# A change to a kernel

A Trainium2 kernel in raw Bass. Each change is traced through the code before it is run; then its result is given, and at the end why.

## The kernel

This version passes the check below. Parts that the changes do not touch are left out, as marked.

~~~python
from contextlib import ExitStack
import concourse.bass as bass
from concourse import mybir
F32 = mybir.dt.float32
F32R = mybir.dt.float32r
I32 = mybir.dt.int32
ALU = mybir.AluOpType
ACT = mybir.ActivationFunctionType
AX_X = mybir.AxisListType.X
P = 128
TOK = 512
SB = TOK // P
EPS = 1e-5
def minlstm_gated_moe_kernel(
    nc, x, w_zf, b_zf, w_hf, b_hf, w_zs, b_zs, w_hs, b_hs, w_g, b_g, w_s1, w_s2, w_e1, w_e2, w_r, out
):
    _, S, D = x.shape
    DF = w_zf.shape[1]
    F = w_s1.shape[1]
    NE = w_r.shape[1]
    NT = S // TOK
    NB = S // P
    K = D // P
    KF = F // P
    assert 2 * DF == D and K == 4 and SB == 4 and KF == 2 and NT % 2 == 0 and S % TOK == 0
    Q = 32
    NQ = P // Q
    G = TOK // Q
    assert D == NQ * P and K == NQ
    NPJ = 6
    PU = 4 * K + KF
# ... lines 32 to 34 left out
    x_v = x.rearrange("a (b p) d -> p (a b) d", p=P)
    out_v = out.rearrange("a (b p) d -> p (a b) d", p=P)
    x_quad = x.rearrange("a (b r) (q j) -> q r (a b) j", r=Q, q=NQ)
    out_quad = out.rearrange("a (b r) (q j) -> q r (a b) j", r=Q, q=NQ)
    ctx = ExitStack()
    with ctx:
        def sb(name, shape, dt=F32):
            return ctx.enter_context(nc.sbuf_tensor(name, shape, dt))
        def sem(name):
            return ctx.enter_context(nc.semaphore(name))
        wz_hi, wz_lo = sb("wz_hi", [P, K, D], F32R), sb("wz_lo", [P, K, D], F32R)
        wh_hi, wh_lo = sb("wh_hi", [P, K, D], F32R), sb("wh_lo", [P, K, D], F32R)
        wg_hi, wg_lo = sb("wg_hi", [P, K, D], F32R), sb("wg_lo", [P, K, D], F32R)
        w1_hi, w1_lo = sb("w1_hi", [P, K, F], F32R), sb("w1_lo", [P, K, F], F32R)
        w2_hi, w2_lo = sb("w2_hi", [P, KF, D], F32R), sb("w2_lo", [P, KF, D], F32R)
# ... lines 50 to 64 stand in the diff
        a = sb("a", [P, 2, TOK])
        zh = sb("zh", [P, 2, TOK])
        h = sb("h", [P, K, TOK])
        h_hi, h_lo = sb("h_hi", [P, K, TOK], F32R), sb("h_lo", [P, K, TOK], F32R)
        gate = sb("gate", [P, K, TOK])
        relu = sb("relu", [P, KF, TOK])
# ... lines 71 to 76 stand in the diff
        fb_relu_out = relu[:, 0, 0:F]
        w1_in = fb_hid
        bias = sb("bias", [P, 3 * K])
        bias_rows, bias_cols = sb("bias_rows", [Q, 2, Q]), sb("bias_cols", [Q, 2 * Q])
        neg_bz = sb("neg_bz", [P, K])
        ident = sb("ident", [P, P])
# ... lines 83 to 88 left out
        fb_gap, fb_is_one = sb("fb_gap", [P, SB]), sb("fb_is_one", [P, SB])
        fb_prob = sb("fb_prob", [P, SB, NE])
        flag = sb("flag", [1, 1], I32)
# ... lines 92 to 100 stand in the diff
        ident_zeroed, ident_ready, const_ready = sem("ident_zeroed"), sem("ident_ready"), sem("const_ready")
# ... lines 102 to 108 stand in the diff
        products_done = sem("products_done")
        z_a_ready, zh_ready, scan_done = sem("z_a_ready"), sem("zh_ready"), sem("scan_done")
        h_hi_ready, h_lo_ready = sem("h_hi_ready"), sem("h_lo_ready")
        relu_ready, hid_ready = sem("relu_ready"), sem("hid_ready")
# ... lines 113 to 118 stand in the diff
        OUT = [12, 14, 16, 17]
        FFN1_DONE = FFN1 + KF
        def pj_bank(u):
            return pj[u % NPJ]
        def reached(eng, semaphore, value):
            if not (isinstance(value, int) and value <= 0):
                eng.wait_ge(semaphore, value)
# ... lines 126 to 131 left out
        fb_loaded, fb_xn_ready, fb_turned, fb_xT_ready = (
            sem(n) for n in ("fb_loaded", "fb_xn_ready", "fb_turned", "fb_xT_ready"))
        fb_w_loaded, fb_hid_done, fb_relu, fb_hid_ready = (
            sem(n) for n in ("fb_w_loaded", "fb_hid_done", "fb_relu", "fb_hid_ready"))
        fb_hid_turned, fb_hidT_ready, fb_y_done, fb_y_added = (
            sem(n) for n in ("fb_hid_turned", "fb_hidT_ready", "fb_y_done", "fb_y_added"))
        fb_routed, fb_route = sem("fb_routed"), sem("fb_route")
# ... lines 139 to 204 stand in the diff
                        sp.wait_ge(fb_y_done, (t * NE + e) * SB + 1)
                        sp.dma_start(fb_w1, w_e1[bass.ds(e, 1), :, :].rearrange("a (k p) f -> p (a k) f", p=P)).then_inc(fb_w_loaded, 16)
# ... lines 207 to 213 stand in the diff
            pool.memset(minus_half[:, :], -0.5).then_inc(const_ready, 1)
            pool.memset(ones[:, :], 1.0).then_inc(const_ready, 1)
            pool.wait_ge(ident_zeroed, 1)
            pool.affine_select(out=ident[:, :], in_=ident[:, :], compare_op=ALU.not_equal, fill=1.0,
# ... lines 218 to 220 left out
            for part, b, row in ((0, b_zf, 0), (0, b_zs, 8), (0, b_hf, 16), (0, b_hs, 24), (1, b_g, 0)):
                n = b.shape[0] // Q
                pool.dma_start(bias_rows[row:row + n, part, :], b.rearrange("(n c) -> n c", c=Q)).then_inc(bias_loaded, 16)
# ... lines 224 to 296 stand in the diff
                    act.activation(relu[:, f, :], pj_bank(FFN1 + f)[:, :], ACT.Relu).then_inc(relu_ready, 1)
                    if f == 0:
# ... lines 299 to 312 stand in the diff
            tiles(act, one_tile)
        @block.vector
        def _(dve):
            def ln_stats(t):
                reached(dve, x_loaded, 16 * t)
                reached(dve, mean_var_ready, SB * t)
                for s in range(SB):
                    dve.bn_stats(stats[:, s, :], x_tok[:, s, :]).then_inc(stats_ready, 1)
# ... lines 321 to 327 stand in the diff
                dve.wait_ge(mean_var_ready, SB * t + SB)
# ... lines 329 to 352 stand in the diff
                                  ALU.subtract).then_inc(hid_lo_ready, 1)
            def routing_bound():
                wr_i = wr_in[:, :, :].rearrange("p k (i a) -> p k i a", a=1).to_broadcast([P, K, NE, NE])
                wr_j = wr_in[:, :, :].rearrange("p k (a j) -> p k a j", a=1).to_broadcast([P, K, NE, NE])
                dve.wait_ge(w_loaded["r"], 16)
                dve.tensor_tensor(pair[:, :, :, 0:NE], wr_i, wr_j, ALU.subtract).then_inc(bound_step, 1)
# ... lines 359 to 364 left out
            def routing_flag():
# ... lines 366 to 368 left out
                dve.tensor_scalar(safe[:, :], far[:, :], SAFE_DIST, None, ALU.is_lt).then_inc(bound_step, 1)
                dve.wait_ge(bound_step, 6)
                dve.tensor_scalar(flag[:, :], safe[:, :], -1.0, 1.0, ALU.mult, ALU.add).then_inc(flag_ready, 1)
            def lo_part(t, c):
                dve.wait_ge(h_hi_ready, K * t + c + 1)
                dve.tensor_tensor(h_lo[:, c, :], h[:, c, :], h_hi[:, c, :].bitcast(F32),
# ... lines 375 to 381 stand in the diff
                    dve.scalar_tensor_tensor(zh[:, c % 2, :], pj_bank(Z_H + 2 * c + 1)[:, :], bias[:, K + c:K + c + 1],
                                             z[:, c % 2, :], ALU.add, ALU.mult).then_inc(zh_ready, 1)
                    if c:
                        lo_part(t, c - 1)
                    elif not last:
# ... lines 387 to 392 left out
                    if c == 0 and not last:
                        ln_stats_done(t + 1)
                    dve.tensor_tensor_scan(h[:, c, :], a[:, c % 2, :], zh[:, c % 2, :],
                                           0.0 if first else h[:, c, TOK - 1:TOK],
                                           ALU.mult, ALU.add).then_inc(scan_done, 1)
# ... lines 398 to 417 stand in the diff
                    if m == 0:
                        reached(dve, y_stored, 16 * NQ * t)
# ... lines 420 to 438 stand in the diff
                gated(1)
                next_x((3,), (1,))
                plus_ffn(0)
                gated(2)
# ... lines 443 to 448 left out
                gated(3)
                next_x((), (3,))
                plus_ffn(2)
                turn_y(2)
                plus_ffn(3)
# ... lines 454 to 491 stand in the diff
            with dve.If(routed > 0):
                prob_flat = fb_prob[:, :, :].rearrange("p s e -> p (s e)")
                mean_rstd_flat = mean_rstd_all[:, :, :].rearrange("p b v -> p (b v)")
                dve.sem_inc(fb_y_added, 1)
# ... lines 496 to 502 stand in the diff
                        dve.wait_ge(fb_turned, t * K + k + 1)
                        dve.tensor_copy(fb_xT[:, k, :], pj[k][:, :]).then_inc(fb_xT_ready, 1)
                    dve.wait_ge(fb_routed, t + 1)
                    dve.tensor_copy(fb_logits[:, :, :], tp[0][:, 0:SB * NE].rearrange("p (s e) -> p s e", e=NE)).then_inc(fb_route, 1)
# ... lines 507 to 535 left out
        def _(pe):
            def three(dst, pairs, hook=None):
                for i, (s_hi, s_lo, m_hi, m_lo) in enumerate(pairs):
                    if hook:
                        hook(i)
                    for j, (st, mv) in enumerate(((s_hi, m_hi), (s_lo, m_hi), (s_hi, m_lo))):
                        end = i == len(pairs) - 1 and j == 2
                        mm = pe.matmul(dst, st, mv, start=(i == 0 and j == 0), stop=end)
                return mm
# ... lines 545 to 557 stand in the diff
                            reached(pe, gate_ready, K * t - {1: 1, 3: 0}[u])
                        elif u == 6:
                            pe.wait_ge(z_a_ready, 2 * (K * t) + 2)
# ... lines 561 to 579 stand in the diff
                if last:
                    pe.wait_ge(bound_step, 4)
# ... lines 582 to 599 stand in the diff
                gate_product(1)
                pe.wait_ge(z_a_ready, 2 * (K * t + 3) + 2)
                pe.wait_ge(hid_lo_ready, KF * t + KF)
                out_product(0)
                pe.wait_ge(zh_ready, K * t + 4)
                gate_product(2)
                pe.wait_ge(hid_ready, KF * t + 1)
                out_product(1)
                pe.wait_ge(hid_ready, KF * t + 2)
                gate_product(3)
                pe.wait_ge(gate_ready, K * t + 1)
                out_product(2)
# ... lines 612 to 625 stand in the diff
            with pe.If(routed > 0):
                pe.wait_ge(sum_ready, K * NT)
                pe.sem_inc(fb_y_done, 1)
                with pe.Fori(0, NT) as t:
# ... lines 630 to 636 stand in the diff
                        for k in range(K):
                            mm = pe.matmul(tp[0][:, s * NE:(s + 1) * NE], fb_xT[:, k, s * P:(s + 1) * P], wr_in[:, k, :],
                                           start=(k == 0), stop=(k == K - 1))
                    mm.then_inc(fb_routed, 1)
                    with pe.Fori(0, NE) as e:
                        pe.wait_ge(fb_y_added, (t * NE + e) * SB + 1)
                        pe.wait_ge(fb_w_loaded, (t * NE + e + 1) * 32)
                        for s in range(SB):
                            for k in range(K):
                                mm = pe.matmul(pj[s][:, 0:F], fb_xT[:, k, s * P:(s + 1) * P], fb_w1[:, k, :],
# ... lines 647 to 649 left out
                        for f in range(KF):
                            for s in range(SB):
                                mm = pe.transpose(tp[f][:, s * P:(s + 1) * P], fb_hid[:, s, f * P:(f + 1) * P], ident[:, :])
                            mm.then_inc(fb_hid_turned, 1)
                        pe.wait_ge(fb_hidT_ready, (t * NE + e + 1) * KF)
                        for s in range(SB):
                            for f in range(KF):
                                mm = pe.matmul(pj[s][:, :], fb_hidT[:, f, s * P:(s + 1) * P], fb_w2[:, f, :],
# ... lines 658 to 681 left out
~~~

## The check

Each version is built for the chip and then run in the instruction-level simulator with its race detector on. The run must end, and the outputs must be finite and agree with the reference within bounds. A version can fail by a data race, a semaphore race, a deadlock, NaN or inf, wrong values, a read of memory that it has not written, or a refusal by the build. The simulator fills memory that was never written with NaN and refuses most reads of bytes that still belong to an earlier tile.

## Change 1, to the kernel above

~~~diff
--- before.py
+++ after.py
@@ -50,15 +50,14 @@
         wz_in, w2_in = sb("wz_in", [P, K, D])[:, :, :], sb("w2_in", [P, KF, D])[:, :, :]
         wr_in = sb("wr_in", [P, K, NE])
         x_tok = sb("x_tok", [P, SB, D])
-        x_q = sb("x_q", [P, 2, G, P])
-        xn = sb("xn", [P, G, P])
-        xn_tok = xn[:, :, :].rearrange("p (s a) b -> p s (a b)", s=SB)
+        x_q = sb("x_q", [P, G, P])
+        xn_q = sb("xn_q", [P, G, P])
+        xn_0 = xn_q[:, :, :].rearrange("p (s a) b -> p s (a b)", s=SB)
         xT = sb("xT", [P, K, TOK])
         stats = sb("stats", [P, SB, 6])
         mean_rstd = sb("mean_rstd", [P, SB, 2])
         var_eps = sb("var_eps", [P, SB])
         minus_half = sb("minus_half", [P, SB])
-        mean_rstd_q = sb("mean_rstd_q", [P, G, 2])
         mean_rstd_all = sb("mean_rstd_all", [P, NB, 2])
         xT_hi, xT_lo = sb("xT_hi", [P, K, TOK], F32R), sb("xT_lo", [P, K, TOK], F32R)
         z = sb("z", [P, 2, TOK])
@@ -71,6 +70,7 @@
         hid = sb("hid", [P, KF, TOK])
         hidT_hi, hidT_lo = sb("hidT_hi", [P, KF, TOK], F32R), sb("hidT_lo", [P, KF, TOK], F32R)
         y = sb("y", [P, G, P])
+        yT_half = sb("yT_half", [P, 2, G // 2, Q])
         wg_in = gate[:, :, :]
         wh_in = y[:, :, :].rearrange("p (k a) b -> p k (a b)", k=K)
         fb_hid = hid[:, :, :].rearrange("p a (s f) -> p (a s) f", f=F)
@@ -92,9 +92,9 @@
         pj = [ctx.enter_context(nc.psum_tensor(f"pj{i}", [P, TOK], F32)) for i in range(NPJ)]
         tp = [ctx.enter_context(nc.psum_tensor(f"tp{i}", [P, TOK], F32)) for i in range(KF)]
         x0_loaded = [sem(f"x0_loaded{s}") for s in range(SB)]
-        x_loaded, xq_loaded = sem("x_loaded"), [sem(f"xq_loaded{i}") for i in range(2)]
+        x_loaded, xn_moved, xq_loaded = sem("x_loaded"), sem("xn_moved"), sem("xq_loaded")
         bias_loaded = sem("bias_loaded")
-        W = ["zf", "hf", "zs", "hs", "w1", "g", "w2", "r"]
+        W = ["z", "h", "w1", "g", "w2", "r"]
         w_loaded = {n: sem(f"w_loaded_{n}") for n in W}
         w_hi = {n: sem(f"w_hi_{n}") for n in W}
         w_ready = {n: sem(f"w_ready_{n}") for n in W}
@@ -102,7 +102,7 @@
         neg_bz_ready = sem("neg_bz_ready")
         bias_zeroed, bias_turned, bias_spread = sem("bias_zeroed"), sem("bias_turned"), sem("bias_spread")
         stats_ready, mean_var_ready, var_eps_ready = sem("stats_ready"), sem("mean_var_ready"), sem("var_eps_ready")
-        rstd_ready, ln_kept, spread_ready = sem("rstd_ready"), sem("ln_kept"), sem("spread_ready")
+        rstd_ready, ln_kept = sem("rstd_ready"), sem("ln_kept")
         xn_ready, xT_ready, xT_hi_ready, xT_lo_ready = (
             sem(n) for n in ("xn_ready", "xT_ready", "xT_hi_ready", "xT_lo_ready"))
         hid_hi_ready, hid_lo_ready = sem("hid_hi_ready"), sem("hid_lo_ready")
@@ -113,6 +113,7 @@
         gate_ready, gated_ready = sem("gate_ready"), sem("gated_ready")
         sum_ready, y_turned, y_ready, y_stored = (
             sem(n) for n in ("sum_ready", "y_turned", "y_ready", "y_stored"))
+        out_turned, plus_x_ready = sem("out_turned"), sem("plus_x_ready")
         bound_step, dist_summed, flag_ready = sem("bound_step"), sem("dist_summed"), sem("flag_ready")
         Z_H, FFN1 = 0, 2 * K
         GATE = [10, 11, 13, 15]
@@ -139,66 +140,82 @@
         fb_w1, fb_w2 = wz_in[:, :, 0:F], w2_in[:, :, :]
         fb_xT, fb_hidT = h, zh
         fb_y = y[:, :, :].rearrange("p (s a) b -> p s (a b)", s=SB)
-        def xT_turned(t, k):
-            return pj[k + 1][:, :] if isinstance(t, int) and t == 0 else xT[:, k, :]
         def load_rows(eng, dst, w, semaphore):
             rows = w.rearrange("(q j r) f -> q r j f", q=NQ, j=K)
             for q in range(NQ):
                 eng.dma_start(dst[q * Q:(q + 1) * Q, :, :], rows[q]).then_inc(semaphore, 16)
-        def in_order(w, q):
-            return w[:, :, :].rearrange("p k (m q c) -> p k m q c", m=K, q=NQ)[:, :, :, q, :]
-        def loaded(w_in, q):
-            return w_in.rearrange("p k (q m c) -> p k m q c", m=K, q=NQ)[:, :, :, q, :]
-        FAST, SLOW, ALL = (0, 1), (2, 3), (0, 1, 2, 3)
+        def columns(w, k, m):
+            return w[:, k, m * P:(m + 1) * P]
+        def loaded(w_in, m):
+            return w_in.rearrange("p k (q m c) -> p k m q c", m=K, q=NQ)[:, :, m, :, :]
+        def chunk(w, m):
+            return w[:, :, m * P:(m + 1) * P].rearrange("p k (q c) -> p k q c", q=NQ)
+        W_IN = {"z": (wz_in, wz_hi, wz_lo), "h": (wh_in, wh_hi, wh_lo), "g": (wg_in, wg_hi, wg_lo),
+                "w2": (w2_in, w2_hi, w2_lo)}
         def feats(m):
             return slice(m * Q, (m + 1) * Q)
-        def spread(eng, copy, t):
-            eng.wait_ge(rstd_ready, t + SB)
-            reached(eng, xn_ready, G * t)
-            dst = mean_rstd_q[:, :, :].rearrange("p (s i) v -> p i s v", i=NQ)
-            for i in range(NQ):
-                for q in range(NQ):
-                    copy(dst[q * Q:(q + 1) * Q, i, :, :], mean_rstd[i * Q:(i + 1) * Q, :, :]).then_inc(spread_ready, 1)
+        def out_order(last):
+            return ((10, 11, 12, 13), tuple(range(14, 14 + 2 * K))) if last else (GATE, OUT)
         block = ctx.enter_context(nc.Block())
         @block.sync
         def _(sp):
-            def load_quad(t, parity):
+            def load_quad(t):
                 for q in range(NQ):
-                    sp.dma_start(x_q[q * Q:(q + 1) * Q, parity, :, :],
-                                 x_quad[q, :, bass.ts(t, G), :]).then_inc(xq_loaded[parity], 16)
-            for s in range(SB):
-                sp.dma_start(x_tok[:, s, :], x_v[:, s, :]).then_inc(x0_loaded[s], 16)
-            load_rows(sp, wz_in[:, :, 0:DF], w_zf, w_loaded["zf"])
-            load_rows(sp, wz_in[:, :, DF:D], w_zs, w_loaded["zs"])
-            sp.wait_ge(xn_ready, G)
-            sp.dma_start(x_tok[:, :, :], x_v[:, SB:2 * SB, :]).then_inc(x_loaded, 16)
-            load_rows(sp, w1_in, w_s1, w_loaded["w1"])
-            load_rows(sp, wg_in, w_g, w_loaded["g"])
-            sp.dma_start(w2_in, w_s2.rearrange("(k p) f -> p k f", p=P)).then_inc(w_loaded["w2"], 16)
-            sp.dma_start(wr_in[:, :, :], w_r.rearrange("(k p) e -> p k e", p=P)).then_inc(w_loaded["r"], 16)
-            load_quad(1, 1)
-            load_quad(0, 0)
+                    sp.dma_start(x_q[q * Q:(q + 1) * Q, :, :], x_quad[q, :, bass.ts(t, G), :]).then_inc(xq_loaded, 16)
+            def move_xn(t):
+                sp.wait_ge(xn_ready, SB * t + SB)
+                sp.wait_ge(xT_ready, K * t)
+                xn_by_group = xn_q[:, :, :].rearrange("p (s i) j -> p s i j", i=NQ)
+                for q in range(NQ):
+                    for i in range(NQ):
+                        sp.dma_start(xn_by_group[q * Q:(q + 1) * Q, :, i, :],
+                                     x_tok[i * Q:(i + 1) * Q, :, q * P:(q + 1) * P]).then_inc(xn_moved, 16)
             def load_tok(t):
-                sp.wait_ge(stats_ready, SB * t)
+                sp.wait_ge(xn_moved, 16 * NQ * NQ * (t - 1))
                 sp.dma_start(x_tok[:, :, :], x_v[:, bass.ts(t, SB), :]).then_inc(x_loaded, 16)
             def store(t):
                 sp.wait_ge(y_ready, K * t + K)
                 for q in range(NQ):
                     sp.dma_start(out_quad[q, :, bass.ts(t, G), :],
                                  y[q * Q:(q + 1) * Q, :, :]).then_inc(y_stored, 16)
-            with sp.Fori(0, NT // 2 - 1) as i:
-                for parity in range(2):
-                    load_tok(2 * i + parity + 2)
-                    store(2 * i + parity)
-                    load_quad(2 * i + parity + 2, parity)
+            for s in range(SB - 1):
+                sp.dma_start(x_tok[:, s, :], x_v[:, s, :]).then_inc(x0_loaded[s], 16)
+            load_rows(sp, wz_in[:, :, 0:DF], w_zf, w_loaded["z"])
+            load_rows(sp, wz_in[:, :, DF:D], w_zs, w_loaded["z"])
+            sp.dma_start(x_tok[:, SB - 1, :], x_v[:, SB - 1, :]).then_inc(x0_loaded[SB - 1], 16)
+            load_rows(sp, wh_in[:, :, 0:DF], w_hf, w_loaded["h"])
+            load_rows(sp, wh_in[:, :, DF:D], w_hs, w_loaded["h"])
+            load_rows(sp, w1_in, w_s1, w_loaded["w1"])
+            sp.wait_ge(xn_ready, SB)
+            sp.dma_start(x_tok[:, :, :], x_v[:, SB:2 * SB, :]).then_inc(x_loaded, 16)
+            load_rows(sp, wg_in, w_g, w_loaded["g"])
+            sp.dma_start(w2_in, w_s2.rearrange("(k p) f -> p k f", p=P)).then_inc(w_loaded["w2"], 16)
+            sp.dma_start(wr_in[:, :, :], w_r.rearrange("(k p) e -> p k e", p=P)).then_inc(w_loaded["r"], 16)
+            load_quad(0)
+            move_xn(1)
+            load_tok(2)
+            with sp.Fori(1, NT - 2) as t:
+                store(t - 1)
+                load_quad(t)
+                move_xn(t + 1)
+                load_tok(t + 2)
+            store(NT - 3)
+            load_quad(NT - 2)
+            move_xn(NT - 1)
             store(NT - 2)
-            store(NT - 1)
+            load_quad(NT - 1)
+            for half in range(2):
+                sp.wait_ge(y_ready, K * (NT - 1) + (half + 1) * K)
+                for q in range(2):
+                    g = slice(half * (G // 2), (half + 1) * (G // 2))
+                    sp.dma_start(out_quad[q, :, (NT - 1) * G:NT * G, :][:, g, :],
+                                 y[q * Q:(q + 1) * Q, g, :]).then_inc(y_stored, 16)
             sp.wait_ge(flag_ready, 1)
             routed = sp.value_load(flag[0:1, 0:1])
-            sp.wait_ge(y_stored, 16 * NQ * NT)
+            sp.wait_ge(y_stored, 16 * NQ * (NT + 1))
             with sp.If(routed > 0):
                 with sp.Fori(0, NT) as t:
-                    sp.wait_ge(y_stored, t * 16 + 16 * NQ * NT)
+                    sp.wait_ge(y_stored, t * 16 + 16 * NQ * (NT + 1))
                     sp.dma_start(x_tok[:, :, :], x_v[:, bass.ts(t, SB), :]).then_inc(fb_loaded, 16)
                     sp.dma_start(fb_y, out_v[:, bass.ts(t, SB), :]).then_inc(fb_loaded, 16)
                     with sp.Fori(0, NE) as e:
@@ -207,7 +224,7 @@
                         sp.dma_start(fb_w2, w_e2[bass.ds(e, 1), :, :].rearrange("a (k p) f -> p (a k) f", p=P)).then_inc(fb_w_loaded, 16)
                     sp.wait_ge(fb_y_added, (t + 1) * (NE * SB) + 1)
                     sp.dma_start(out_v[:, bass.ts(t, SB), :], fb_y).then_inc(y_stored, 16)
-                sp.wait_ge(y_stored, 16 * NQ * NT + 16 * NT)
+                sp.wait_ge(y_stored, 16 * NQ * (NT + 1) + 16 * NT)
         @block.gpsimd
         def _(pool):
             pool.memset(ident[:, :], 0.0).then_inc(ident_zeroed, 1)
@@ -224,73 +241,71 @@
             def inverse_std(t):
                 pool.wait_ge(var_eps_ready, t + SB)
                 pool.tensor_tensor(mean_rstd[:, :, 1], var_eps[:, :], minus_half[:, :], ALU.pow).then_inc(rstd_ready, 1)
-            def split_lo(n, lo, full, hi):
-                pool.wait_ge(w_hi[n], 1)
-                pool.tensor_tensor(lo, full, hi.bitcast(F32), ALU.subtract).then_inc(w_ready[n], 1)
-            def split_lo_quarters(n, lo, full, hi, quarters):
-                for i, q in enumerate(quarters):
-                    pool.wait_ge(w_hi[n], i + 1)
-                    pool.tensor_tensor(in_order(lo, q), loaded(full, q), in_order(hi, q).bitcast(F32),
-                                       ALU.subtract).then_inc(w_ready[n], 1)
             pool.wait_ge(const_ready, 2)
             for s in range(SB):
                 pool.wait_ge(var_eps_ready, s + 1)
                 pool.tensor_tensor(mean_rstd[:, s, 1:2], var_eps[:, s:s + 1], minus_half[:, s:s + 1],
                                    ALU.pow).then_inc(rstd_ready, 1)
-            split_lo_quarters("zf", wz_lo, wz_in, wz_hi, FAST)
-            split_lo_quarters("hf", wh_lo, wh_in, wh_hi, FAST)
+            pool.wait_ge(bias_turned, 1)
+            by_kind = bias_cols[:, 0:3 * K * NQ].rearrange("c (v q m) -> c v q m", v=3, q=NQ)
+            for q in range(NQ):
+                pool.tensor_copy(bias[q * Q:(q + 1) * Q, :].rearrange("c (v m) -> c v m", v=3),
+                                 by_kind[:, :, q, :]).then_inc(bias_spread, 1)
+            pool.wait_ge(bias_spread, NQ)
+            pool.tensor_scalar(neg_bz[:, :], bias[:, 0:K], -1.0, None, ALU.mult).then_inc(neg_bz_ready, 1)
             inverse_std(1)
-            split_lo("w1", w1_lo[:, :, 0:F], w1_in[:, :, :], w1_hi[:, :, 0:F])
-            split_lo_quarters("g", wg_lo, wg_in, wg_hi, ALL)
-            split_lo_quarters("w2", w2_lo, w2_in, w2_hi, ALL)
             with pool.Fori(2, NT) as t:
                 inverse_std(t)
         @block.scalar
         def _(act):
             act.preload_act_table(ACT.Sigmoid)
-            def split_hi(n, hi, full, loads):
+            def split_hi(n, m, loads=NQ):
+                full, hi, _ = W_IN[n]
                 act.wait_ge(w_loaded[n], 16 * loads)
-                act.activation(hi, full, ACT.Copy).then_inc(w_hi[n], 1)
-            def split_hi_quarters(n, hi, full, quarters, loads=NQ):
-                act.wait_ge(w_loaded[n], 16 * loads)
-                for q in quarters:
-                    act.activation(in_order(hi, q), loaded(full, q), ACT.Copy).then_inc(w_hi[n], 1)
+                act.activation(chunk(hi, m), loaded(full, m), ACT.Copy).then_inc(w_hi[n], 1)
             def xT_hi_part(t, k):
                 act.wait_ge(xT_ready, K * t + k + 1)
                 reached(act, products_done, PU * t - PU + FFN1_DONE)
-                act.activation(xT_hi[:, k, :], xT_turned(t, k), ACT.Copy).then_inc(xT_hi_ready, 1)
+                act.activation(xT_hi[:, k, :], xT[:, k, :], ACT.Copy).then_inc(xT_hi_ready, 1)
+            def x0T_hi_part(s):
+                act.wait_ge(xT_ready, s + 1)
+                act.activation(xT_hi[:, :, s * P:(s + 1) * P], pj[s + 1][:, :].rearrange("p (k r) -> p k r", k=K),
+                               ACT.Copy).then_inc(xT_hi_ready, 1)
             def hid_hi_part(t, f):
                 act.wait_ge(hid_ready, KF * t + f + 1)
                 act.activation(hidT_hi[:, f, :], hid[:, f, :], ACT.Copy).then_inc(hid_hi_ready, 1)
-            load_rows(act, wh_in[:, :, 0:DF], w_hf, w_loaded["hf"])
-            load_rows(act, wh_in[:, :, DF:D], w_hs, w_loaded["hs"])
-            split_hi_quarters("zf", wz_hi, wz_in, FAST)
-            split_hi_quarters("zs", wz_hi, wz_in, SLOW)
-            xT_hi_part(0, 0)
-            xT_hi_part(0, 1)
-            split_hi_quarters("hf", wh_hi, wh_in, FAST)
-            xT_hi_part(0, 2)
-            xT_hi_part(0, 3)
-            split_hi_quarters("hs", wh_hi, wh_in, SLOW)
+            x0T_hi_part(0)
+            x0T_hi_part(1)
+            split_hi("z", 0, loads=2 * NQ)
+            split_hi("h", 0, loads=2 * NQ)
+            x0T_hi_part(2)
+            x0T_hi_part(3)
+            split_hi("z", 1, loads=2 * NQ)
+            split_hi("h", 1, loads=2 * NQ)
             def one_tile(t, parity, last=False):
+                first = isinstance(t, int) and t == 0
+                gate_order, _ = out_order(last)
                 for c in range(K):
                     act.wait_ge(products_done, PU * t + 2 * c + 1)
                     reached(act, scan_done, K * t + c - 1)
-                    if isinstance(t, int) and t == 0 and c == 0:
+                    if first and c == 0:
                         act.wait_ge(neg_bz_ready, 1)
                     u = pj_bank(Z_H + 2 * c)
                     act.activation(z[:, c % 2, :], u[:, :], ACT.Sigmoid, bias=bias[:, c:c + 1]).then_inc(z_a_ready, 1)
                     act.activation(a[:, c % 2, :], u[:, :], ACT.Sigmoid, bias=neg_bz[:, c:c + 1], scale=-1.0).then_inc(z_a_ready, 1)
                     if c:
                         hi_part(t, c - 1)
-                    if isinstance(t, int) and t == 0 and c == 0:
-                        split_hi("w1", w1_hi[:, :, 0:F], w1_in[:, :, :], loads=NQ)
-                    if isinstance(t, int) and t == 0 and c == 1:
-                        split_hi_quarters("g", wg_hi, wg_in, ALL)
-                    if isinstance(t, int) and t == 0 and c == 2:
-                        split_hi_quarters("w2", w2_hi, w2_in, ALL, loads=1)
-                    if c == 1 and not last:
-                        spread(act, lambda out_, in_: act.activation(out_, in_, ACT.Copy), t + 1)
+                    if first and c < 2:
+                        split_hi("z", c + 2, loads=2 * NQ)
+                        split_hi("h", c + 2, loads=2 * NQ)
+                    if first and c == 2:
+                        act.wait_ge(w_loaded["w1"], 16 * NQ)
+                        for f in range(KF):
+                            cols = slice(f * P, (f + 1) * P)
+                            act.activation(w1_hi[:, :, cols], w1_in[:, :, cols], ACT.Copy).then_inc(w_hi["w1"], 1)
+                    if first and c == 3:
+                        for m in range(K):
+                            split_hi("g", m)
                 for f in range(KF):
                     act.wait_ge(products_done, PU * t + FFN1 + f + 1)
                     reached(act, hid_ready, KF * t - KF + f + 1)
@@ -299,14 +314,26 @@
                         hi_part(t, K - 1)
                 for f in range(KF):
                     hid_hi_part(t, f)
+                if first:
+                    for m in range(K):
+                        split_hi("w2", m, loads=1)
                 for m in range(K):
-                    act.wait_ge(products_done, PU * t + GATE[m] + 1)
+                    act.wait_ge(products_done, PU * t + gate_order[m] + 1)
                     if m == 0:
                         reached(act, y_turned, K * t)
+                    if first and m == 0:
+                        act.wait_ge(w_ready["g"], K)
                     act.activation(gate[:, m, :], pj_bank(GATE[m])[:, :], ACT.Sigmoid,
                                    bias=bias[:, 2 * K + m:2 * K + m + 1]).then_inc(gate_ready, 1)
                     if not last:
                         xT_hi_part(t + 1, m)
+                if last:
+                    for half in range(2):
+                        act.wait_ge(y_ready, K * t + (half + 1) * K)
+                        for q in range(2, NQ):
+                            g = slice(half * (G // 2), (half + 1) * (G // 2))
+                            act.dma_start(out_quad[q, :, (NT - 1) * G:NT * G, :][:, g, :],
+                                          y[q * Q:(q + 1) * Q, g, :]).then_inc(y_stored, 16)
             def hi_part(t, c):
                 act.wait_ge(scan_done, K * t + c + 1)
                 act.activation(h_hi[:, c, :], h[:, c, :], ACT.Copy).then_inc(h_hi_ready, 1)
@@ -321,7 +348,7 @@
             def ln_stats_done(t):
                 dve.wait_ge(stats_ready, SB * t + SB)
                 reached(dve, ln_kept, t)
-                reached(dve, spread_ready, NQ * NQ * (t - 1))
+                reached(dve, xn_ready, SB * t)
             def ln_mean_var(t):
                 for s in range(SB):
                     dve.bn_aggr(mean_rstd[:, s, :], stats[:, s, :]).then_inc(mean_var_ready, 1)
@@ -329,24 +356,49 @@
                 dve.tensor_scalar(var_eps[:, :], mean_rstd[:, :, 1], EPS, None, ALU.add).then_inc(var_eps_ready, 1)
             def keep_mean_rstd(t):
                 dve.tensor_copy(mean_rstd_all[:, bass.ts(t, SB), :], mean_rstd[:, :, :]).then_inc(ln_kept, 1)
-            def ln_apply(t, parity, groups):
-                dve.wait_ge(xq_loaded[parity], 8 * NQ * (t - parity) + 16 * NQ)
-                dve.wait_ge(spread_ready, NQ * NQ * t)
-                reached(dve, xT_ready, K * t)
-                if groups[0] == 0:
-                    keep_mean_rstd(t)
-                for g in groups:
-                    dve.tensor_scalar(xn[:, g, :], x_q[:, parity, g, :], mean_rstd_q[:, g, 0:1],
-                                      mean_rstd_q[:, g, 1:2], ALU.subtract, ALU.mult).then_inc(xn_ready, 1)
+            def ln_apply(t):
+                dve.wait_ge(rstd_ready, t + SB)
+                keep_mean_rstd(t)
+                for s in range(SB):
+                    dve.tensor_scalar(x_tok[:, s, :], x_tok[:, s, :], mean_rstd[:, s, 0:1], mean_rstd[:, s, 1:2],
+                                      ALU.subtract, ALU.mult).then_inc(xn_ready, 1)
             def turn_x(t, j):
-                dve.wait_ge(xn_ready, G * t + G)
+                dve.wait_ge(xn_moved, 16 * NQ * NQ * t)
                 reached(dve, xT_lo_ready, K * t - K + j + 1)
                 dve.transpose(xT[:, j, :].rearrange("p (g r) -> p g r", r=Q),
-                              xn[:, :, feats(j)]).then_inc(xT_ready, 1)
+                              xn_q[:, :, feats(j)]).then_inc(xT_ready, 1)
             def xT_lo_part(t, k):
                 dve.wait_ge(xT_hi_ready, K * t + k + 1)
-                dve.tensor_tensor(xT_lo[:, k, :], xT_turned(t, k), xT_hi[:, k, :].bitcast(F32),
+                dve.tensor_tensor(xT_lo[:, k, :], xT[:, k, :], xT_hi[:, k, :].bitcast(F32),
                                   ALU.subtract).then_inc(xT_lo_ready, 1)
+            def x0_stats(s):
+                dve.wait_ge(x0_loaded[s], 16)
+                dve.bn_stats(stats[:, s, :], x_tok[:, s, :]).then_inc(stats_ready, 1)
+                dve.wait_ge(stats_ready, s + 1)
+                dve.bn_aggr(mean_rstd[:, s, :], stats[:, s, :]).then_inc(mean_var_ready, 1)
+                dve.wait_ge(mean_var_ready, s + 1)
+                dve.tensor_scalar(var_eps[:, s:s + 1], mean_rstd[:, s, 1:2], EPS, None, ALU.add).then_inc(var_eps_ready, 1)
+            def x0_apply(s):
+                dve.wait_ge(rstd_ready, s + 1)
+                dve.tensor_scalar(xn_0[:, s, :].rearrange("p (k q c) -> p q k c", k=K, q=NQ),
+                                  x_tok[:, s, :].rearrange("p (q k c) -> p q k c", k=K, q=NQ),
+                                  mean_rstd[:, s, 0:1], mean_rstd[:, s, 1:2],
+                                  ALU.subtract, ALU.mult).then_inc(xn_ready, 1)
+            def x0T_lo_part(s):
+                dve.wait_ge(xT_hi_ready, s + 1)
+                tok = slice(s * P, (s + 1) * P)
+                dve.tensor_tensor(xT_lo[:, :, tok], pj[s + 1][:, :].rearrange("p (k r) -> p k r", k=K),
+                                  xT_hi[:, :, tok].bitcast(F32), ALU.subtract).then_inc(xT_lo_ready, 1)
+            def split_lo(n, m):
+                full, hi, lo = W_IN[n]
+                dve.wait_ge(w_hi[n], m + 1)
+                dve.tensor_tensor(chunk(lo, m), loaded(full, m), chunk(hi, m).bitcast(F32),
+                                  ALU.subtract).then_inc(w_ready[n], 1)
+            def split_lo_w1(f):
+                cols = slice(f * P, (f + 1) * P)
+                dve.wait_ge(w_hi["w1"], f + 1)
+                dve.tensor_tensor(w1_lo[:, :, cols], w1_in[:, :, cols], w1_hi[:, :, cols].bitcast(F32),
+                                  ALU.subtract).then_inc(w_ready["w1"], 1)
             def hid_lo_part(t, f):
                 dve.wait_ge(hid_hi_ready, KF * t + f + 1)
                 dve.tensor_tensor(hidT_lo[:, f, :], hid[:, f, :], hidT_hi[:, f, :].bitcast(F32),
@@ -375,7 +427,12 @@
                                   ALU.subtract).then_inc(h_lo_ready, 1)
             def one_tile(t, parity, last=False):
                 first = isinstance(t, int) and t == 0
+                _, out_index = out_order(last)
                 for c in range(K):
+                    if first and c < 3:
+                        split_lo("z", c + 1)
+                    if first and c == 3:
+                        split_lo_w1(0)
                     dve.wait_ge(z_a_ready, 2 * (K * t + c) + 1)
                     dve.wait_ge(products_done, PU * t + 2 * c + 2)
                     reached(dve, scan_done, K * t + c - 1)
@@ -398,20 +455,31 @@
                     if not last:
                         if c == 0:
                             ln_mean_var(t + 1)
-                        if c >= 2:
-                            ln_apply(t + 1, 1 - parity, range((c - 2) * G // 2, (c - 1) * G // 2))
+                        if c == 1:
+                            ln_apply(t + 1)
+                    if first and c < 3:
+                        split_lo("h", c + 1)
+                    if first and c == 3:
+                        split_lo_w1(1)
+                        split_lo("g", 0)
+                        split_lo("g", 1)
+                if first:
+                    dve.wait_ge(w_ready["w1"], KF)
                 for f in range(KF):
                     dve.wait_ge(relu_ready, KF * t + f + 1)
                     dve.tensor_tensor(hid[:, f, :], pj_bank(FFN1 + f)[:, :], relu[:, f, :], ALU.mult).then_inc(hid_ready, 1)
                     if f == 0:
                         lo_part(t, K - 1)
+                if first:
+                    split_lo("g", 2)
+                    split_lo("g", 3)
                 if last:
                     routing_flag()
                 def gated(m):
                     dve.wait_ge(gate_ready, K * t + m + 1)
                     dve.tensor_tensor(gate[:, m, :], gate[:, m, :], h[:, m, :], ALU.mult).then_inc(gated_ready, 1)
                 def plus_ffn(m):
-                    dve.wait_ge(products_done, PU * t + OUT[m] + 1)
+                    dve.wait_ge(products_done, PU * t + out_index[m] + 1)
                     dve.wait_ge(gated_ready, K * t + m + 1)
                     dve.tensor_tensor(gate[:, m, :], pj_bank(OUT[m])[:, :], gate[:, m, :], ALU.add).then_inc(sum_ready, 1)
                 def turn_y(m):
@@ -420,19 +488,48 @@
                     dve.wait_ge(sum_ready, K * t + m + 1)
                     dve.transpose(y[:, :, feats(m)], gate[:, m, :].rearrange("p (g r) -> p g r", r=Q)).then_inc(y_turned, 1)
                 def plus_x(m):
-                    if first and m == 0:
-                        dve.wait_ge(xq_loaded[0], 16 * NQ)
+                    if m == 0:
+                        dve.wait_ge(xq_loaded, 16 * NQ * (t + 1))
                     dve.wait_ge(y_turned, K * t + m + 1)
-                    dve.tensor_tensor(y[:, :, feats(m)], y[:, :, feats(m)], x_q[:, parity, :, feats(m)], ALU.add).then_inc(y_ready, 1)
+                    dve.tensor_tensor(y[:, :, feats(m)], y[:, :, feats(m)], x_q[:, :, feats(m)], ALU.add).then_inc(y_ready, 1)
                 def next_x(turns, split):
                     if not last:
                         for j in turns:
                             turn_x(t + 1, j)
                         for k in split:
                             xT_lo_part(t + 1, k)
+                def turn_half(m, half):
+                    g = slice(half * (G // 2), (half + 1) * (G // 2))
+                    tok = slice(half * (TOK // 2), (half + 1) * (TOK // 2))
+                    dve.wait_ge(products_done, PU * t + out_index[half * K + m] + 1)
+                    dve.transpose(yT_half[:, m % 2, :, :],
+                                  pj_bank(OUT[m])[:, tok].rearrange("p (g r) -> p g r", r=Q)).then_inc(out_turned, 1)
+                    dve.wait_ge(out_turned, half * K + m + 1)
+                    dve.tensor_tensor(y[:, g, feats(m)], y[:, g, feats(m)], yT_half[:, m % 2, :, :], ALU.add).then_inc(y_ready, 1)
+                if last:
+                    for f in range(KF):
+                        hid_lo_part(t, f)
+                    for m in range(K):
+                        gated(m)
+                        dve.wait_ge(gated_ready, K * t + m + 1)
+                        if m == 0:
+                            dve.wait_ge(y_stored, 16 * NQ * t)
+                        dve.transpose(y[:, :, feats(m)], gate[:, m, :].rearrange("p (g r) -> p g r", r=Q)).then_inc(y_turned, 1)
+                        if m == 0:
+                            dve.wait_ge(xq_loaded, 16 * NQ * (t + 1))
+                        dve.wait_ge(y_turned, K * t + m + 1)
+                        dve.tensor_tensor(y[:, :, feats(m)], y[:, :, feats(m)], x_q[:, :, feats(m)], ALU.add).then_inc(plus_x_ready, 1)
+                    dve.wait_ge(plus_x_ready, K)
+                    for half in range(2):
+                        for m in range(K):
+                            turn_half(m, half)
+                    return
                 next_x((0,), ())
                 for f in range(KF):
                     hid_lo_part(t, f)
+                if first:
+                    for m in range(K):
+                        split_lo("w2", m)
                 next_x((1,), ())
                 gated(0)
                 next_x((2,), (0,))
@@ -454,38 +551,23 @@
                 plus_x(2)
                 turn_y(3)
                 plus_x(3)
-            def split_lo_quarters(n, lo, full, hi, quarters):
-                for i, q in enumerate(quarters):
-                    dve.wait_ge(w_hi[n], i + 1)
-                    dve.tensor_tensor(in_order(lo, q), loaded(full, q), in_order(hi, q).bitcast(F32),
-                                      ALU.subtract).then_inc(w_ready[n], 1)
-            for s in range(SB):
-                dve.wait_ge(x0_loaded[s], 16)
-                dve.bn_stats(stats[:, s, :], x_tok[:, s, :]).then_inc(stats_ready, 1)
-                dve.wait_ge(stats_ready, s + 1)
-                dve.bn_aggr(mean_rstd[:, s, :], stats[:, s, :]).then_inc(mean_var_ready, 1)
-                dve.wait_ge(mean_var_ready, s + 1)
-                dve.tensor_scalar(var_eps[:, s:s + 1], mean_rstd[:, s, 1:2], EPS, None, ALU.add).then_inc(var_eps_ready, 1)
-            for s in range(SB):
-                dve.wait_ge(rstd_ready, s + 1)
-                dve.tensor_scalar(xn_tok[:, s, :].rearrange("p (k q c) -> p q k c", k=K, q=NQ),
-                                  x_tok[:, s, :].rearrange("p (q k c) -> p q k c", k=K, q=NQ),
-                                  mean_rstd[:, s, 0:1], mean_rstd[:, s, 1:2],
-                                  ALU.subtract, ALU.mult).then_inc(xn_ready, G // SB)
-            keep_mean_rstd(0)
-            split_lo_quarters("zs", wz_lo, wz_in, wz_hi, SLOW)
-            for k in range(K):
-                xT_lo_part(0, k)
-            split_lo_quarters("hs", wh_lo, wh_in, wh_hi, SLOW)
+            x0_stats(0)
+            x0_stats(1)
+            x0_apply(0)
+            x0_stats(2)
+            x0_apply(1)
+            x0T_lo_part(0)
+            x0T_lo_part(1)
+            split_lo("z", 0)
+            x0_stats(3)
+            x0_apply(2)
+            split_lo("h", 0)
+            x0_apply(3)
             dve.wait_ge(bias_loaded, 16 * 5)
             dve.transpose(bias_cols[:, :], bias_rows[:, :, :].rearrange("r a c -> r (a c)")).then_inc(bias_turned, 1)
-            dve.wait_ge(bias_turned, 1)
-            by_kind = bias_cols[:, 0:3 * K * NQ].rearrange("c (v q m) -> c v q m", v=3, q=NQ)
-            for q in range(NQ):
-                dve.tensor_copy(bias[q * Q:(q + 1) * Q, :].rearrange("c (v m) -> c v m", v=3),
-                                by_kind[:, :, q, :]).then_inc(bias_spread, 1)
-            dve.wait_ge(bias_spread, NQ)
-            dve.tensor_scalar(neg_bz[:, :], bias[:, 0:K], -1.0, None, ALU.mult).then_inc(neg_bz_ready, 1)
+            x0T_lo_part(2)
+            x0T_lo_part(3)
+            keep_mean_rstd(0)
             tiles(dve, one_tile)
             dve.wait_ge(flag_ready, 1)
             routed = dve.value_load(flag[0:1, 0:1])
@@ -496,7 +578,7 @@
                 with dve.Fori(0, NT) as t:
                     dve.wait_ge(fb_loaded, (t + 1) * 32)
                     for s in range(SB):
-                        dve.tensor_scalar(xn_tok[:, s, :], x_tok[:, s, :], mean_rstd_flat[:, bass.ds(t * (2 * SB) + 2 * s, 1)],
+                        dve.tensor_scalar(xn_0[:, s, :], x_tok[:, s, :], mean_rstd_flat[:, bass.ds(t * (2 * SB) + 2 * s, 1)],
                                           mean_rstd_flat[:, bass.ds(t * (2 * SB) + 2 * s + 1, 1)],
                                           ALU.subtract, ALU.mult).then_inc(fb_xn_ready, 1)
                     for k in range(K):
@@ -545,13 +627,13 @@
             def keep_busy(n):
                 for _ in range(n):
                     pe.transpose(tp[0][:, 0:P], ident[:, :], ident[:, :])
-            def columns(w, k, m):
-                return w[:, k, m * P:(m + 1) * P]
             def one_tile(t, parity, last=False):
                 first = isinstance(t, int) and t == 0
                 for c in range(K):
-                    for kind, (whi, wlo) in enumerate(((wz_hi, wz_lo), (wh_hi, wh_lo))):
+                    for kind, (n, whi, wlo) in enumerate((("z", wz_hi, wz_lo), ("h", wh_hi, wh_lo))):
                         u = 2 * c + kind
+                        if first and c == 0:
+                            continue
                         if u in (0, 2, 4, 5):
                             reached(pe, sum_ready, K * t - {0: 3, 2: 2, 4: 1, 5: 0}[u])
                         elif u in (1, 3):
@@ -561,19 +643,29 @@
                         else:
                             pe.wait_ge(zh_ready, K * t + 1)
                         if first:
-                            for half in "fs":
-                                pe.wait_ge(w_ready["zh"[kind] + half], 2)
+                            pe.wait_ge(w_ready[n], c + 1)
                         three(pj_bank(u)[:, :],
                               [(columns(whi, k, c), columns(wlo, k, c), xT_hi[:, k, :], xT_lo[:, k, :]) for k in range(K)],
                               (lambda k: pe.wait_ge(xT_lo_ready, K * t + k + 1)) if u == 0 else None,
                               ).then_inc(products_done, 1)
+                    if first and c == 0:
+                        for half in range(2):
+                            tok = slice(half * (TOK // 2), (half + 1) * (TOK // 2))
+                            pe.wait_ge(xT_lo_ready, 2 * half + 2)
+                            for u, n, whi, wlo in ((0, "z", wz_hi, wz_lo), (1, "h", wh_hi, wh_lo)):
+                                pe.wait_ge(w_ready[n], 1)
+                                mm = three(pj_bank(u)[:, tok],
+                                           [(columns(whi, k, 0), columns(wlo, k, 0), xT_hi[:, k, tok], xT_lo[:, k, tok])
+                                            for k in range(K)])
+                                if half:
+                                    mm.then_inc(products_done, 1)
                 for f in range(KF):
                     if f == 0:
                         pe.wait_ge(z_a_ready, 2 * (K * t + 1) + 2)
                     else:
                         pe.wait_ge(zh_ready, K * t + 2)
                     if first:
-                        pe.wait_ge(w_ready["w1"], 1)
+                        pe.wait_ge(w_ready["w1"], f + 1)
                     three(pj_bank(FFN1 + f)[:, :],
                           [(columns(w1_hi, k, f), columns(w1_lo, k, f), xT_hi[:, k, :], xT_lo[:, k, :]) for k in range(K)],
                           ).then_inc(products_done, 1)
@@ -582,18 +674,36 @@
                     pe.wait_ge(const_ready, 2)
                     pe.matmul(tp[0][0:1, 0:NE * (NE + 1)], ones[:, :], dist[:, :], start=True, stop=True).then_inc(dist_summed, 1)
                 def gate_product(m):
-                    if first and m == 0:
-                        pe.wait_ge(w_ready["g"], NQ)
+                    if first:
+                        pe.wait_ge(w_ready["g"], m + 1)
                     three(pj_bank(GATE[m])[:, :],
                           [(columns(wg_hi, k, m), columns(wg_lo, k, m), h_hi[:, k, :], h_lo[:, k, :]) for k in range(K)],
                           (lambda k: pe.wait_ge(h_lo_ready, K * t + k + 1)) if m == 0 else None,
                           ).then_inc(products_done, 1)
-                def out_product(m):
-                    if first and m == 0:
-                        pe.wait_ge(w_ready["w2"], NQ)
-                    three(pj_bank(OUT[m])[:, :],
-                          [(columns(w2_hi, f, m), columns(w2_lo, f, m), hidT_hi[:, f, :], hidT_lo[:, f, :]) for f in range(KF)],
+                def out_product(m, tok=slice(0, TOK)):
+                    if first:
+                        pe.wait_ge(w_ready["w2"], m + 1)
+                    three(pj_bank(OUT[m])[:, tok],
+                          [(columns(w2_hi, f, m), columns(w2_lo, f, m), hidT_hi[:, f, tok], hidT_lo[:, f, tok]) for f in range(KF)],
                           ).then_inc(products_done, 1)
+                if last:
+                    pe.wait_ge(z_a_ready, 2 * (K * t + 2) + 2)
+                    gate_product(0)
+                    pe.wait_ge(zh_ready, K * t + 3)
+                    gate_product(1)
+                    pe.wait_ge(zh_ready, K * t + 4)
+                    gate_product(2)
+                    pe.wait_ge(hid_ready, KF * t + 2)
+                    gate_product(3)
+                    pe.wait_ge(z_a_ready, 2 * (K * t + 3) + 2)
+                    pe.wait_ge(hid_lo_ready, KF * t + KF)
+                    for half in range(2):
+                        tok = slice(half * (TOK // 2), (half + 1) * (TOK // 2))
+                        for m in range(K):
+                            if m >= 2 and half == 0:
+                                pe.wait_ge(gate_ready, K * t + m - 1)
+                            out_product(m, tok)
+                    return
                 pe.wait_ge(z_a_ready, 2 * (K * t + 2) + 2)
                 gate_product(0)
                 pe.wait_ge(zh_ready, K * t + 3)
@@ -612,14 +722,13 @@
                 pe.wait_ge(gate_ready, K * t + 2)
                 out_product(3)
             pe.wait_ge(ident_ready, 1)
-            keep_busy(36)
+            keep_busy(28)
             for s in range(SB):
-                pe.wait_ge(xn_ready, (s + 1) * G // SB)
-                for j in range(K):
-                    mm = pe.transpose(pj[j + 1][:, s * P:(s + 1) * P], xn_tok[:, s, j * P:(j + 1) * P], ident[:, :])
-                    if s == SB - 1:
-                        mm.then_inc(xT_ready, 1)
-            keep_busy(10)
+                pe.wait_ge(xn_ready, s + 1)
+                for k in range(K):
+                    mm = pe.transpose(pj[s + 1][:, k * P:(k + 1) * P], xn_0[:, s, k * P:(k + 1) * P], ident[:, :])
+                mm.then_inc(xT_ready, 1)
+                keep_busy(6)
             tiles(pe, one_tile)
             pe.wait_ge(flag_ready, 1)
             routed = pe.value_load(flag[0:1, 0:1])
@@ -630,7 +739,7 @@
                     pe.wait_ge(fb_xn_ready, (t + 1) * SB)
                     for k in range(K):
                         for s in range(SB):
-                            mm = pe.transpose(pj[k][:, s * P:(s + 1) * P], xn_tok[:, s, k * P:(k + 1) * P], ident[:, :])
+                            mm = pe.transpose(pj[k][:, s * P:(s + 1) * P], xn_0[:, s, k * P:(k + 1) * P], ident[:, :])
                         mm.then_inc(fb_turned, 1)
                     pe.wait_ge(fb_xT_ready, (t + 1) * K)
                     for s in range(SB):
~~~

### Trace

1. The hunks in order.
- Buffers: `x_q` drops to one [P, G, P] slot. `xn` becomes `xn_q` with view `xn_0`. `mean_rstd_q` goes and `yT_half` arrives.
- Semaphores: adds `xn_moved`, `out_turned`, `plus_x_ready`; `xq_loaded` becomes single; `spread_ready` goes; the weight keys merge to z and h.
- Helpers: `chunk`, `loaded`, `W_IN`, `out_order`.
- SP: `move_xn`, new load order, peeled loop, last tile stored by halves, `y_stored` totals.
- Pool: weight splits go; bias spread and `neg_bz` arrive.
- ACT: per-chunk `split_hi`, `x0T_hi_part`, last-tile order and DMAs.
- DVE: in-place `ln_apply`, `x0_*`, `split_lo`, `turn_half`, a last-tile branch.
- PE: tile 0 c=0 in halves, last tile's output products in halves, transposes into `pj[s+1]`.

2. Is `x_tok` ordered? The tile-1 load waits `xn_ready` 4, after all four `x0_apply`. `ln_apply(1)` rewrites `x_tok` after `ln_stats_done(1)` waits `stats_ready` 8. `move_xn(1)` waits `xn_ready` 8 and `xT_ready` 4, so the PE reads of `xn_0` are over. It issues 16 DMAs, 256 counts. `load_tok(2)` waits 256*(2-1) = 256, the full total. `turn_x(1,j)` waits 256. `move_xn(2)` waits `xT_ready` 8, so all four turns have read `xn_q`. All waits are on full totals. Closed.

3. SP loop, with NT=4 as an example: before it, quad 0, move 1, tok 2. Trip t=1: store 0, quad 1, move 2, tok 3. Then store 1, quad 2, move 3, store 2, quad 3. Every tile is covered once. `load_quad(t)` follows `store(t-1)`, which waits `y_ready` 4t, so `plus_x` of t-1 has read `x_q`. `plus_x` waits 64*(t+1), which is the total. `move_xn(t+1)` needs only c==1 of tile t, so no cycle forms. S is not printed; `load_tok(2)` needs NT above 2.

4. Store total: NT-1 full stores give 64 each; the last gives 2 halves times (2 SP + 2 ACT) DMAs = 128. The sum is 64*(NT+1), matching `16 * NQ * (NT + 1)`. The last tile raises `y_ready` 4 per half, and both queues wait K*t+4 and K*t+8. Closed.

5. Tile 0 layout: `xn_0` block k holds (q,c) for feature q*128+k*32+c, the same order as `load_rows`. The transpose puts block k in `pj[s+1][:, k*P:...]`, and `x0T_hi_part` reads it as "(k r)". PE half 0 waits `xT_lo_ready` 2, so both readers of pj1 and pj2 are finished before u=1 writes pj1. Half 1 waits 4. Does the second `start=True` spoil half 0? By the Trainium skill's PSUM page, it clears bits and not data, and the half-0 group in that bank is complete. `products_done` rises only in half 1, so nobody reads pj0 or pj1 in between. Closed.

6. Start-up order on DVE and ACT: `x0T_lo_part(0)` and `(1)` need ACT's first two; `split_lo("z",0)` and `("h",0)` need the next two splits, all before ACT waits for `xT_ready` 3. `x0_apply(2)` needs `rstd_ready` 3, from stats already computed. In tile 0, `split_lo("z",2)` at c=1 needs ACT's split after c=0; `split_lo("z",3)` at c=2 needs ACT after c=1, whose `hi_part` needs scan 1, done. w1 at c=3 needs ACT c=2, whose `hi_part` needs scan 2, done. All four g chunks come at ACT c=3. w2 follows `hid_hi_part` on ACT and `hid_lo_part` on DVE. No cycle.

7. Aliases: gate over `wg_in` is closed by ACT's `w_ready["g"], K`. hid over `w1_in` is closed by `dve.wait_ge(w_ready["w1"], KF)`. y over `wh_in`: all h splits raise `w_ready`, which PE waits before products that lead to the first `turn_y`. Closed.

8. Pool now writes `bias` from `bias_cols` after `bias_turned` 1, and `neg_bz` after `bias_spread` 4. ACT waits `neg_bz_ready`; DVE reads `bias` only after `z_a_ready`, raised behind that wait. Each copy moves 32 partitions from partition 0 to 32q; the Trainium skill does not forbid differing input and output starts for a plain copy.

9. `yT_half`: may the transpose for m+2 overwrite what the add for m reads? Between them DVE waits `out_turned` for the transpose of m+1, issued after that add; VectorE is strict FIFO by the Trainium skill's PSUM page. This closes to the extent that completion follows that FIFO order.

10. Last-tile counts: gate products are indices 10 to 13, output products 14 to 17 for half 0 and 18 to 21 for half 1; `out_index[half * K + m] + 1` gives 15 to 22. Banks: gate pj4, pj5, pj1, pj3, each freed by the z_a, zh or hid wait before it. Outputs pj0, pj2, pj4, pj5; m=2 waits `gate_ready` K*t+1, m=3 K*t+2. The half-0 writes are guarded.

11. Are the half-1 writes guarded? For half 1, PE runs `out_product(m, tok)` with columns 256:512 of the same banks, and the only wait inside the loop is under `if m >= 2 and half == 0`. On DVE, `turn_half(0, 0)` waits `products_done` PU*t+15 and then runs `dve.transpose(yT_half..., pj_bank(OUT[m])[:, tok]...)` on pj0 columns 0:256. PE writes pj0 columns 256:512 as index 18. DVE's wait names index 14 only, and PE waits on neither `out_turned` nor `y_ready`.

12. Does another wait order them? DVE reaches `turn_half` after `plus_x_ready` K, with `gate_ready` K*t+4 and `xq_loaded` before it. None depends on half 1 of PE, and PE has no later wait on DVE. So the read of pj0[:, 0:256] is unordered against the write of pj0[:, 256:512]. The same holds for pj2, pj4 and pj5 with m=1, 2, 3.

13. Do disjoint columns save it? All 128 partitions are involved, hence the same quadrants. The Trainium skill's PSUM page states that a TensorE write and a VectorE read in one bank × quadrant collide even at different addresses, and that ordering must go by bank. The half-1 `start=True` also changes written-bits over the whole bank. The bytes differ, so values would be right if only bytes were compared; under the bank rule this is a conflict.

14. Weighing: the handoffs of `x_tok`, `xn_q`, `x_q`, `y` and the weights close, and the counts agree. What remains is the last tile's half-1 matmuls sharing a bank with DVE's half-0 transposes, with no ordering in either direction on any schedule. The doubt is whether the detector works by bank or by bytes. The forecast is a PSUM bank conflict in the last tile.

Verdict before the run: it fails with a data race (chance of passing: 32 in 100).

### Result

The version failed with a data race.

~~~text
PsumBankConflict: PSUM bank conflict (core 0): DVE READ(pj0) and the earlier PE WRITE(pj0) both use PSUM bank 0, partitions 0-31, and nothing orders them: the earlier instruction is PE instruction #3171 and engine DVE is only synchronized with PE instructions through #3147.
Prior Instruction I-2765 :  PE Matmult out=[dt.float32@pj0_set+256:[[512, 128], [1, 256]]] in=[dt.float32r@hidT_lo_set+768:[[1024, 128], [1, 256]], dt.float32r@w2_hi_set+512:[[1024, 128], [1, 128]]] start_tensor_calc=False stop_tensor_calc=True tile_size=(128, 128) tile_position=(0, 0)  update:S[products_done]++1
Current Instruction I-1447 : DVE StreamTranspose wait:S[products_done]>=285 out=[dt.float32@yT_half_set:[[512, 128], [1, 256]]] in=[dt.float32@pj0_set:[[512, 128], [1, 256]]]  update:S[out_turned]++1
~~~

## Trying a fix

Steps 11 to 13 found this: PE #3171 ends the half-1 product of m=0 in pj0; the half-0 transpose covers PE only through #3147. PE needs `out_turned` per bank. Separately, `sum_ready` no longer reaches the fallback's K * NT; `out_turned` 2 * K replaces that wait.

~~~diff
--- before.py
+++ after.py
@@ -703,4 +703,6 @@
                             if m >= 2 and half == 0:
                                 pe.wait_ge(gate_ready, K * t + m - 1)
+                            if half == 1:
+                                pe.wait_ge(out_turned, m + 1)
                             out_product(m, tok)
                     return
@@ -734,5 +736,5 @@
             routed = pe.value_load(flag[0:1, 0:1])
             with pe.If(routed > 0):
-                pe.wait_ge(sum_ready, K * NT)
+                pe.wait_ge(out_turned, 2 * K)
                 pe.sem_inc(fb_y_done, 1)
                 with pe.Fori(0, NT) as t:
~~~

Half-1 product m starts only after the half-0 transpose has read its bank, and half-1 transposes already wait for their own product. No cycle forms: transpose m needs only half-0 product m. All eight `turn_half` calls reach the fallback's count 2 * K. The remaining risk is a later fault, in `yT_half` reuse or the half stores, which the stop in the last tile hid. Chance of passing: 88 in 100.

The patched version passed the check.

The run confirms that the PSUM conflict is gone; it was not run on a chip. The wait cures the fault but gives up overlap: half-1 products no longer run beside the `plus_x_ready` work. The forecast's "transpose m needs only half-0 product m" is false: DVE first waits `plus_x_ready` K, hence all four gates. Those precede half 1, so no cycle forms. The fallback hunk is unproven: no run tested it alone, and no printed result shows that the branch under `routed > 0` was entered.

## Why change 1 failed

The deciding rule is the Trainium skill's PSUM page: a TensorE write and a VectorE read may not overlap in one bank × quadrant, whatever the columns. The earlier kernel made one full-width product per `m`, read after its count. A chip would be harmed whenever the two overlap: error 1004, and mostly wrong data in the read.

The second fault follows from counting: a wait for at least a count ends only if the increments reach it.

The trace in hindsight. The forecast was right, and steps 11 to 13 decided it with the right pair. Step 12's "PE has no later wait on DVE" is false: `pe.wait_ge(flag_ready, 1)` follows, though after the half-1 writes, so it orders nothing here. Step 14's "the counts agree" is false. In the printed lines `sum_ready` rises only in `plus_ffn`, which the last tile skips by `return`. With 16 tiles it stops at K·(NT−1) = 60 while the routed branch waits for K·NT = 64. That is a missed hang whenever `routed > 0`, which no printed result shows. The patched version waits there for `out_turned` 2·K = 8, the full total of the eight `turn_half` calls.

The result settles step 14's doubt about bank or bytes: the checker goes by bank and partitions. Step 9 leaned on FIFO order for completion. The failing run does not settle it, but the patched version keeps the same `yT_half` order and passed the race detector.

To carry over. When a change splits a PSUM product into column halves so that one half is read while the other is computed, check that the halves lie in different banks or are ordered. When a last-tile branch returns early, recount every semaphore it no longer raises against later waits, including those in runtime branches.
